# A change to a kernel

A Trainium2 kernel in Tile for eight cores. Each change is traced through the code before it is run; then its result is given, and at the end why.

## The inputs

From the reference program:

~~~python
kernel_name = 'mk_audio_tower_d1_tok_audfeat1024_r4_4cb25a'
~~~

The reference program's inputs, by name, type and shape, before any split over the cores:

~~~text
x: bfloat16 [32, 375, 256]
L0_tok_Wv: bfloat16 [256, 256]
L0_tok_bv: bfloat16 [256]
L0_tok_Wo: bfloat16 [256, 256]
L0_tok_bo: bfloat16 [256]
L0_tok_decay_w: bfloat16 [32]
L0_attn_wq: bfloat16 [256, 256]
L0_attn_bq: bfloat16 [256]
L0_attn_wk: bfloat16 [256, 256]
L0_attn_bk: bfloat16 [256]
L0_attn_wv: bfloat16 [256, 256]
L0_attn_bv: bfloat16 [256]
L0_attn_wo: bfloat16 [256, 256]
L0_attn_bo: bfloat16 [256]
L0_ffn_router_w: bfloat16 [256, 16]
L0_ffn_wg_r: bfloat16 [16, 256, 64]
L0_ffn_wu_r: bfloat16 [16, 256, 64]
L0_ffn_wd_r: bfloat16 [16, 64, 256]
L0_ffn_wg_s: bfloat16 [2, 256, 128]
L0_ffn_wu_s: bfloat16 [2, 256, 128]
L0_ffn_wd_s: bfloat16 [2, 128, 256]
~~~

## The kernel

This version passes the check below.

~~~python
import concourse.bass as bass
import concourse.tile as tile
from concourse import mybir
F32 = mybir.dt.float32
BF = mybir.dt.bfloat16
HF = mybir.dt.float16
ALU = mybir.AluOpType
ACTF = mybir.ActivationFunctionType
NS = 4
T = 376
TP = 384
D = 256
NH = 16
def input_shard_spec():
    return {"x": (("core_a", "core_b", "hbm"), None, None)}
def kernel(tc, ins, outs):
    nc = tc.nc
    out = outs[0]
    x = ins["x"]
    def col2(ap):
        return ap.rearrange("(k p) -> p k", p=128)
    wz_d = nc.dram_tensor("wz_scratch", [1, 288], BF)
    comb_d = [nc.dram_tensor(f"comb_scratch{s}", [16, TP], BF) for s in range(NS)]
    with (
        tc.sbuf_pool(name="const", bufs=1) as cp,
        tc.sbuf_pool(name="seq", bufs=1) as sp,
        tc.sbuf_pool(name="work", bufs=2) as wp,
        tc.psum_pool(name="psc", bufs=2) as psc,
        tc.psum_pool(name="pgu", bufs=3) as pgu,
        tc.psum_pool(name="ppv", bufs=1) as ppv,
        tc.psum_pool(name="pmm", bufs=2) as pmm,
    ):
        ident = cp.tile([128, 128], BF, name="ident")
        nc.gpsimd.memset(ident[:], 0.0)
        nc.gpsimd.affine_select(out=ident[:], in_=ident[:], compare_op=ALU.not_equal, fill=1.0, base=0,
                                pattern=[[-1, 128]], channel_multiplier=1)
        identh = cp.tile([128, 128], HF, name="identh")
        nc.vector.tensor_copy(identh[:], ident[:])
        zrow = cp.tile([1, 288], BF, name="zrow")
        nc.vector.memset(zrow[:], 0.0)
        nc.sync.dma_start(out=wz_d[:, 127:159], in_=ins["L0_tok_decay_w"][:].rearrange("(o n) -> o n", o=1))
        nc.sync.dma_start(out=wz_d[:, 0:127], in_=zrow[0:1, 0:127])
        nc.sync.dma_start(out=wz_d[:, 159:288], in_=zrow[0:1, 159:288])
        xs = []
        for s in range(NS):
            xt = sp.tile([128, 3, D], BF, name=f"x{s}")
            xs.append(xt)
        def load_x(s, eng):
            eng.dma_start(out=xs[s][:, 0:2, :], in_=x[s, 0:256, :].rearrange("(c p) d -> p c d", p=128))
            eng.dma_start(out=xs[s][0:119, 2, :], in_=x[s, 256:375, :])
        def wload(name, src, shape, eng):
            t = cp.tile(shape, BF, name=name)
            eng.dma_start(out=t[:], in_=src)
            return t
        kp = "(k p) n -> p k n"
        wo_t = wload("wot", ins["L0_tok_Wo"][:, :].rearrange(kp, p=128), [128, 2, D], nc.scalar)
        wv_t = wload("wvt", ins["L0_tok_Wv"][:, :].rearrange(kp, p=128), [128, 2, D], nc.scalar)
        load_x(0, nc.sync)
        wbc = cp.tile([128, 32], BF, name="wbc")
        nc.gpsimd.dma_start(out=wbc[:], in_=ins["L0_tok_decay_w"][:].rearrange("(o n) -> o n", o=1).broadcast_to([128, 32]))
        hk = cp.tile([128, 160], BF, name="hk")
        nc.sync.dma_start(out=hk[:], in_=bass.AP(wz_d, 0, [[1, 128], [1, 160]]))
        def cload(name, src):
            t = cp.tile([128, 2], BF, name=name)
            nc.gpsimd.dma_start(out=t[:], in_=col2(src), allow_slow_non_contiguous=True)
            return t
        bv_t = cload("bvt", ins["L0_tok_bv"][:])
        bo_t = cp.tile([128, D], BF, name="bot")
        nc.gpsimd.dma_start(out=bo_t[:], in_=ins["L0_tok_bo"][:].rearrange("(o n) -> o n", o=1).broadcast_to([128, D]))
        wq = wload("wq", ins["L0_attn_wq"][:, :].rearrange(kp, p=128), [128, 2, D], nc.sync)
        wk = wload("wk", ins["L0_attn_wk"][:, :].rearrange(kp, p=128), [128, 2, D], nc.sync)
        wv = wload("wv", ins["L0_attn_wv"][:, :].rearrange(kp, p=128), [128, 2, D], nc.sync)
        bq = cload("bq", ins["L0_attn_bq"][:])
        bk = cload("bk", ins["L0_attn_bk"][:])
        bva = cload("bva", ins["L0_attn_bv"][:])
        bo_a = cp.tile([128, D], BF, name="boa")
        nc.gpsimd.dma_start(out=bo_a[:], in_=ins["L0_attn_bo"][:].rearrange("(o n) -> o n", o=1).broadcast_to([128, D]))
        load_x(1, nc.sync)
        wo = wload("wo", ins["L0_attn_wo"][:, :].rearrange(kp, p=128), [128, 2, D], nc.sync)
        rw = wload("rw", ins["L0_ffn_router_w"][:, :].rearrange(kp, p=128), [128, 2, 16], nc.sync)
        load_x(2, nc.sync)
        load_x(3, nc.sync)
        wg = cp.tile([128, 2, 1280], BF, name="wg")
        wu = cp.tile([128, 2, 1280], BF, name="wu")
        wd = cp.tile([128, 10, D], BF, name="wd")
        for t, r, sh in ((wg, "L0_ffn_wg_r", "L0_ffn_wg_s"), (wu, "L0_ffn_wu_r", "L0_ffn_wu_s")):
            for k in range(2):
                nc.sync.dma_start(
                    out=t[:, k, 1024:1280].rearrange("p (n m) -> p n m", m=128),
                    in_=ins[sh][:, 128 * k:128 * (k + 1), :].rearrange("n p m -> p n m"))
                nc.sync.dma_start(
                    out=t[:, k, 0:1024].rearrange("p (e m) -> p e m", m=64),
                    in_=ins[r][:, 128 * k:128 * (k + 1), :].rearrange("e p m -> p e m"))
        nc.sync.dma_start(out=wd[:, 0:8, :], in_=ins["L0_ffn_wd_r"][:, :, :].rearrange("e m d -> (e m) d").rearrange("(c p) d -> p c d", p=128))
        nc.sync.dma_start(out=wd[:, 8:10, :], in_=ins["L0_ffn_wd_s"][:, :, :].rearrange("n p d -> p n d"))
        sel = cp.tile([16, 1024], BF, name="sel")
        nc.gpsimd.tensor_copy(sel[:].rearrange("p (e m) -> p e m", m=64), ident[0:16, 0:16].unsqueeze(2).broadcast_to([16, 16, 64]))
        mhalf = cp.tile([128, 3], F32, name="mhalf")
        nc.gpsimd.memset(mhalf[:], -0.5)
        band = cp.tile([128, 160], BF, name="band")
        nc.vector.tensor_copy(band[:], hk[:, ::-1])
        sumw = cp.tile([128, 1], F32, name="sumw")
        nc.vector.tensor_reduce(out=sumw[:], in_=wbc[:], axis=mybir.AxisListType.X, op=ALU.add)
        woT = cp.tile([128, 2, D], BF, name="woT")
        for jk in range(2):
            pt = pmm.tile([128, 512], F32, tag="mm", name="ps")
            ptb = pt[:].bitcast(BF)
            for ok in range(2):
                nc.tensor.transpose(ptb[:, 128 * ok:128 * ok + 128], wo_t[:, ok, 128 * jk:128 * jk + 128], ident[:])
            nc.vector.tensor_copy(woT[:, jk, :], ptb[:, 0:256])
        wc = cp.tile([128, 2, D], HF, name="wc")
        for ik in range(2):
            pt = pmm.tile([128, 512], F32, tag="mm", name="ps")
            for jk in range(2):
                nc.tensor.matmul(pt[:, 0:256], lhsT=wv_t[:, jk, 128 * ik:128 * ik + 128], rhs=woT[:, jk, :],
                                 start=(jk == 0), stop=(jk == 1))
            nc.vector.tensor_copy(wc[:, ik, :], pt[:, 0:256])
        bc = cp.tile([128, D], F32, name="bc")
        pt = pmm.tile([128, 512], F32, tag="mm", name="ps")
        for jk in range(2):
            nc.tensor.matmul(pt[:, 0:256], lhsT=bv_t[:, jk:jk + 1].broadcast_to([128, 128]), rhs=woT[:, jk, :],
                             start=(jk == 0), stop=(jk == 1))
        nc.vector.scalar_tensor_tensor(out=bc[:], in0=pt[:, 0:256], scalar=sumw[:], in1=bo_t[:], op0=ALU.mult, op1=ALU.add)
        boe = cp.tile([128, D], F32, name="boe")
        def make_boe():
            pt = pmm.tile([128, 512], F32, tag="mm", name="ps")
            for jk in range(2):
                nc.tensor.matmul(pt[:, 0:256], lhsT=bva[:, jk:jk + 1].broadcast_to([128, 128]), rhs=wo[:, jk, :],
                                 start=(jk == 0), stop=(jk == 1))
            nc.vector.tensor_tensor(out=boe[:], in0=pt[:, 0:256], in1=bo_a[:], op=ALU.add)
        bqf = cp.tile([128, 2], F32, name="bqf")
        bkf = cp.tile([128, 2], F32, name="bkf")
        nc.vector.tensor_copy(bqf[:], bq[:])
        nc.vector.tensor_copy(bkf[:], bk[:])
        mask8 = cp.tile([128, 8], F32, name="mask8")
        nc.gpsimd.memset(mask8[:], 1.0)
        nc.gpsimd.affine_select(out=mask8[:], in_=mask8[:], compare_op=ALU.is_ge, fill=0.0, base=0,
                                pattern=[[-16, 8]], channel_multiplier=1)
        nc.gpsimd.affine_select(out=mask8[:], in_=mask8[:], compare_op=ALU.is_ge, fill=0.0, base=15,
                                pattern=[[16, 8]], channel_multiplier=-1)
        kpad_all = sp.tile([128, NS, NH, TP], HF, name="kpad")
        vaug_all = sp.tile([128, NS, 3, NH, 17], HF, name="vaug")
        qT_all = sp.tile([128, NS, 2, TP], HF, name="qT")
        h_all = sp.tile([128, NS, 3, D], F32, name="h")
        kpads = [kpad_all[:, i] for i in range(NS)]
        vaugs = [vaug_all[:, i] for i in range(NS)]
        for i in range(NS):
            nc.gpsimd.memset(vaugs[i][:, :, :, 16:17], 1.0)
            if i:
                (nc.vector if i == 1 else nc.gpsimd).memset(kpads[i].bitcast(mybir.dt.uint32), 0)
        bounds = cp.tile([1, NS], F32, name="bounds")
        flag = cp.tile([1, 1], mybir.dt.int32, name="flag")
        st = [dict() for _ in range(NS)]
        def layernorm(src, dst, tagp):
            stats = wp.tile([128, 3, 6], F32, tag=tagp + "st", name="stats")
            mv = wp.tile([128, 3, 2], F32, tag=tagp + "mv", name="mv")
            rstd = wp.tile([128, 3], F32, tag=tagp + "rs", name="rstd")
            for m in range(3):
                nc.vector.bn_stats(out=stats[:, m, :], in_=src[:, m, :])
                nc.vector.bn_aggr(out=mv[:, m, :], in_=stats[:, m, :])
            nc.gpsimd.tensor_scalar(out=rstd[:], in0=mv[:, :, 1], scalar1=1e-5, scalar2=None, op0=ALU.add)
            nc.gpsimd.tensor_tensor(out=rstd[:], in0=rstd[:], in1=mhalf[:], op=ALU.pow)
            for m in range(3):
                nc.vector.tensor_scalar(out=dst[:, m, :], in0=src[:, m, :], scalar1=mv[:, m, 0:1],
                                        scalar2=rstd[:, m:m + 1], op0=ALU.subtract, op1=ALU.mult)
        def transpose_tiles(src, dst):
            pt = pmm.tile([128, 512], F32, tag="mm", name="ps")
            ptb = pt[:].bitcast(HF)[:, 0:2 * TP].rearrange("p (k t) -> p k t", k=2)
            for k in range(2):
                for m in range(3):
                    nc.tensor.transpose(ptb[:, k, 128 * m:128 * m + 128], src[:, m, 128 * k:128 * k + 128], identh[:])
            nc.scalar.copy(out=dst[:], in_=ptb)
        def add_boe(s):
            h = st[s]["h"]
            nc.gpsimd.tensor_tensor(out=h, in0=h, in1=boe[:].unsqueeze(1).broadcast_to([128, 3, D]), op=ALU.add)
        def phase_a(s):
            xt = xs[s]
            sT = wp.tile([128, 2, TP], HF, tag="sT", name="sT")
            for dk in range(2):
                pt = pgu.tile([128, 512], F32, tag="gu", name="ps")
                for m in range(3):
                    kk = 128 if m < 2 else 119
                    nc.tensor.matmul(pt[:, 128 * m:128 * m + 128], lhsT=xt[0:kk, m, 128 * dk:128 * dk + 128],
                                     rhs=band[0:kk, 0:128], start=True, stop=(m == 0))
                    if m:
                        nc.tensor.matmul(pt[:, 128 * m:128 * m + 32], lhsT=xt[:, m - 1, 128 * dk:128 * dk + 128],
                                         rhs=band[:, 128:160], start=False, stop=True)
                nc.scalar.copy(out=sT[:, dk, :], in_=pt[:, 0:TP])
            yield
            h = h_all[:, s]
            st[s]["h"] = h
            for m in range(3):
                pt = pmm.tile([128, 512], F32, tag="mm", name="ps")
                for dk in range(2):
                    nc.tensor.matmul(pt[:, 0:256], lhsT=sT[:, dk, 128 * m:128 * m + 128], rhs=wc[:, dk, :],
                                     start=(dk == 0), stop=(dk == 1))
                nc.vector.tensor_tensor(out=h[:, m, :], in0=pt[:, 0:256], in1=bc[:], op=ALU.add)
            xn = wp.tile([128, 3, D], HF, tag="xn", name="xn", bufs=3)
            yield
            layernorm(h, xn, "a")
            yield
            xnT = wp.tile([128, 2, TP], HF, tag="xT", name="xnT", bufs=3)
            transpose_tiles(xn, xnT)
            yield
            qT = qT_all[:, s]
            kT = wp.tile([128, 2, TP], HF, tag="kT", name="kT")
            kpad = kpads[s]
            for w_, b_, o_ in ((wk, bkf, kT), (wq, bqf, qT)):
                for hh in range(2):
                    pt = pgu.tile([128, 512], F32, tag="gu", name="ps")
                    for k in range(2):
                        nc.tensor.matmul(pt[:, 0:TP], lhsT=w_[:, k, 128 * hh:128 * hh + 128], rhs=xnT[:, k, :],
                                         start=(k == 0), stop=(k == 1))
                    if w_ is wq:
                        nc.scalar.activation(out=o_[:, hh, :], in_=pt[:, 0:TP], func=ACTF.Identity, bias=b_[:, hh:hh + 1])
                    else:
                        nc.vector.tensor_scalar(out=o_[:, hh, :], in0=pt[:, 0:TP], scalar1=b_[:, hh:hh + 1], scalar2=None, op0=ALU.add)
                    if w_ is wk:
                        for j in range(8):
                            if s == 0:
                                nc.vector.tensor_scalar(out=kpad[:, hh * 8 + j, :], in0=kT[:, hh, :], scalar1=mask8[:, j:j + 1],
                                                        scalar2=None, op0=ALU.mult)
                            else:
                                nc.sync.dma_start(out=kpad[16 * j:16 * j + 16, hh * 8 + j, :], in_=kT[16 * j:16 * j + 16, hh, :])
                    yield
            va = vaugs[s]
            for m in range(3):
                pt = pmm.tile([128, 512], F32, tag="mm", name="ps")
                for k in range(2):
                    nc.tensor.matmul(pt[:, 0:256], lhsT=xnT[:, k, 128 * m:128 * m + 128], rhs=wv[:, k, :],
                                     start=(k == 0), stop=(k == 1))
                nc.scalar.copy(out=va[:, m, :, 0:16], in_=pt[:, 0:256].rearrange("p (h e) -> p h e", e=16))
                yield
            qa = wp.tile([128, 2], F32, tag="qa", name="qa")
            ka = wp.tile([128, 2], F32, tag="ka", name="ka")
            AX = mybir.AxisListType.X
            nc.vector.tensor_reduce(out=qa[:], in_=qT, axis=AX, op=ALU.max, apply_absolute_value=True)
            nc.vector.tensor_reduce(out=ka[:], in_=kT[:], axis=AX, op=ALU.max, apply_absolute_value=True)
            nc.vector.tensor_tensor(out=qa[:], in0=qa[:], in1=ka[:], op=ALU.mult)
            pb = pmm.tile([128, 512], F32, tag="mm", name="ps")
            for hh in range(2):
                nc.tensor.matmul(pb[0:1, 8 * hh:8 * hh + 8], lhsT=qa[:, hh:hh + 1], rhs=mask8[:], start=True, stop=True)
            nc.vector.tensor_reduce(out=bounds[0:1, s:s + 1], in_=pb[0:1, 0:16], axis=AX, op=ALU.max)
            st[s].update(qT=qT, kpad=kpad, va=va)
            if s:
                add_boe(s)
            yield
        BLK = {(0, 0): 0, (0, 1): 1, (0, 2): 2, (1, 1): 3, (1, 2): 4, (2, 2): 5}
        def pv_stage(P, g, va, attn):
            pv = ppv.tile([128, 512], F32, tag="pv", name="pv")
            pvv = pv[:, 0:3 * 68].rearrange("p (m j e) -> p m j e", m=3, e=17)
            for j in range(4):
                for m in range(3):
                    for c in range(m + 1):
                        kk = 128 if c < 2 else 120
                        b = BLK[(c, m)]
                        nc.tensor.matmul(pvv[:, m, j, :], lhsT=P[0:kk, j, 128 * b:128 * b + 128],
                                         rhs=va[0:kk, c, 4 * g + j, :], start=(c == 0), stop=(c == m))
            rc = wp.tile([128, 3, 4], F32, tag="rc", name="rc")
            nc.vector.reciprocal(out=rc[:], in_=pvv[:, :, :, 16])
            nc.vector.tensor_tensor(out=attn[:, :, 64 * g:64 * g + 64].rearrange("p m (j e) -> p m j e", e=16),
                                    in0=pvv[:, :, :, 0:16], in1=rc[:].unsqueeze(3).broadcast_to([128, 3, 4, 16]), op=ALU.mult)
        def attention(s):
            qT, kpad, va = st[s]["qT"], st[s]["kpad"], st[s]["va"]
            attn = wp.tile([128, 3, D], HF, tag="attn", name="attn", bufs=2)
            st[s]["attn"] = attn
            for g in range(4):
                P = wp.tile([128, 4, 768], BF, tag="P", name="P", bufs=3)
                st[s]["P"] = P
                for j in range(4):
                    hd = 4 * g + j
                    hh = hd // 8
                    p0 = psc.tile([128, 512], F32, tag="sc", name="psc")
                    nc.tensor.matmul(p0[:, 0:384], lhsT=kpad[:, hd, 0:128], rhs=qT[:, hh, :], start=True, stop=True)
                    nc.scalar.activation(out=P[:, j, 0:384], in_=p0[:, 0:384], func=ACTF.Exp, scale=0.25)
                    p1 = psc.tile([128, 512], F32, tag="sc", name="psc")
                    nc.tensor.matmul(p1[:, 0:256], lhsT=kpad[:, hd, 128:256], rhs=qT[:, hh, 128:384], start=True, stop=True)
                    nc.tensor.matmul(p1[:, 256:384], lhsT=kpad[:, hd, 256:384], rhs=qT[:, hh, 256:384], start=True, stop=True)
                    nc.scalar.activation(out=P[:, j, 384:768], in_=p1[:, 0:384], func=ACTF.Exp, scale=0.25)
                    yield
                for b in (0, 3, 5):
                    blk = P[:, :, 128 * b:128 * b + 128]
                    nc.gpsimd.affine_select(out=blk, in_=blk, compare_op=ALU.is_ge, fill=0.0, base=0,
                                            pattern=[[0, 4], [1, 128]], channel_multiplier=-1)
                pv_stage(P, g, va, attn)
                yield
        def true_max_attention(s):
            one = bass.ds(s, 1)
            qT, kpad, va, h = (t[:, one].squeeze(1) for t in (qT_all, kpad_all, vaug_all, h_all))
            attn = wp.tile([128, 3, D], HF, tag="slow_at", name="attn", bufs=1)
            with tc.For_i(0, 2, 1) as hh, tc.For_i(0, 8, 1) as j:
                hd = hh * 8 + j
                P = wp.tile([128, 4, 768], BF, tag="P", name="P", bufs=3)
                for m in range(3):
                    n = 128 * (m + 1)
                    ps = pmm.tile([128, 512], F32, tag="mm", name="ps")
                    nc.tensor.matmul(ps[:, 0:n], lhsT=qT[:, bass.ds(hh, 1), 128 * m:128 * m + 128].squeeze(1),
                                     rhs=kpad[:, bass.ds(hd, 1), 0:n].squeeze(1), start=True, stop=True)
                    sc = wp.tile([128, TP], F32, tag="slow_sc", name="sc", bufs=1)
                    nc.vector.tensor_scalar(out=sc[:, 0:n], in0=ps[:, 0:n], scalar1=0.25, scalar2=None, op0=ALU.mult)
                    dg = sc[:, 128 * m:128 * m + 128]
                    nc.gpsimd.affine_select(out=dg, in_=dg, compare_op=ALU.is_ge, fill=-1e30, base=0,
                                            pattern=[[-1, 128]], channel_multiplier=1)
                    nm = wp.tile([128, 1], F32, tag="slow_nm", name="nm", bufs=1)
                    nc.vector.tensor_reduce(out=nm[:], in_=sc[:, 0:n], axis=mybir.AxisListType.X, op=ALU.max, negate=True)
                    Pq = wp.tile([128, TP], BF, tag="slow_p", name="Pq", bufs=1)
                    nc.scalar.activation(out=Pq[:, 0:n], in_=sc[:, 0:n], func=ACTF.Exp, bias=nm[:])
                    pt = pmm.tile([128, 512], F32, tag="mm", name="ps")
                    ptb = pt[:].bitcast(BF)
                    for c in range(m + 1):
                        nc.tensor.transpose(ptb[:, 128 * c:128 * c + 128], Pq[:, 128 * c:128 * c + 128], ident[:])
                    nc.vector.tensor_copy(P[:, m, 0:n], ptb[:, 0:n])
                pv = ppv.tile([128, 512], F32, tag="pv", name="pv")
                for m in range(3):
                    for c in range(m + 1):
                        kk = 128 if c < 2 else 120
                        nc.tensor.matmul(pv[:, 17 * m:17 * m + 17], lhsT=P[0:kk, m, 128 * c:128 * c + 128],
                                         rhs=va[0:kk, c, bass.ds(hd, 1), :].squeeze(1), start=(c == 0), stop=(c == m))
                pvv = pv[:, 0:51].rearrange("p (m e) -> p m e", e=17)
                rc = wp.tile([128, 3, 4], F32, tag="rc", name="rc")
                nc.vector.reciprocal(out=rc[:, :, 0], in_=pvv[:, :, 16])
                nc.vector.tensor_tensor(out=attn[:].rearrange("p m (h e) -> p m h e", e=16)[:, :, bass.ds(hd, 1), :].squeeze(2),
                                        in0=pvv[:, :, 0:16], in1=rc[:, :, 0:1].broadcast_to([128, 3, 16]), op=ALU.mult)
            aT = wp.tile([128, 2, TP], HF, tag="xT", name="aT", bufs=3)
            transpose_tiles(attn, aT)
            for m in range(3):
                pt = pmm.tile([128, 512], F32, tag="mm", name="ps")
                for k in range(2):
                    nc.tensor.matmul(pt[:, 0:256], lhsT=aT[:, k, 128 * m:128 * m + 128], rhs=wo[:, k, :],
                                     start=(k == 0), stop=(k == 1))
                nc.vector.tensor_tensor(out=h[:, m, :], in0=pt[:, 0:256], in1=h[:, m, :], op=ALU.add)
        def guard(started):
            bm = wp.tile([1, 1], F32, tag="bm", name="bm")
            nc.vector.tensor_reduce(out=bm[:], in_=bounds[:], axis=mybir.AxisListType.X, op=ALU.max)
            nc.vector.tensor_scalar(out=flag[:], in0=bm[:], scalar1=240.0, scalar2=None, op0=ALU.is_gt)
            fl = nc.values_load(flag[0:1, 0:1], min_val=0, max_val=1)
            with tc.If(fl > 0):
                with tc.For_i(0, NS, 1) as s:
                    true_max_attention(s)
                for s in range(NS):
                    nc.vector.memset(st[s]["va"][:, :, :, 0:16], 0.0)
                    nc.vector.memset(st[s]["qT"], 0.0)
                    if s in started:
                        nc.vector.memset(st[s]["attn"][:], 0.0)
                nc.vector.memset(st[started[-1]]["P"][:], 1.0)
        def post_a(s):
            attn, h = st[s]["attn"], st[s]["h"]
            aT = wp.tile([128, 2, TP], HF, tag="xT", name="aT", bufs=3)
            transpose_tiles(attn, aT)
            h2 = h
            for m in range(3):
                pt = pmm.tile([128, 512], F32, tag="mm", name="ps")
                for k in range(2):
                    nc.tensor.matmul(pt[:, 0:256], lhsT=aT[:, k, 128 * m:128 * m + 128], rhs=wo[:, k, :],
                                     start=(k == 0), stop=(k == 1))
                nc.vector.tensor_tensor(out=h2[:, m, :], in0=pt[:, 0:256], in1=h[:, m, :], op=ALU.add)
                yield
            xn = wp.tile([128, 3, D], HF, tag="xn", name="xn2", bufs=3)
            layernorm(h2, xn, "b")
            yield
            xT = wp.tile([128, 2, TP], HF, tag="xT", name="x2T", bufs=3)
            transpose_tiles(xn, xT)
            yield
            pr = pmm.tile([128, 512], F32, tag="mm", name="ps")
            for m in range(3):
                for k in range(2):
                    nc.tensor.matmul(pr[:, 16 * m:16 * m + 16], lhsT=xT[:, k, 128 * m:128 * m + 128], rhs=rw[:, k, :],
                                     start=(k == 0), stop=(k == 1))
            lg = wp.tile([128, 3, 16], F32, tag="lg", name="lg")
            nc.vector.tensor_copy(lg[:], pr[:, 0:48].rearrange("p (m e) -> p m e", e=16))
            yield
            mx = wp.tile([128, 3, 8], F32, tag="mx", name="mx")
            for m in range(3):
                nc.vector.max(out=mx[:, m, :], in_=lg[:, m, :])
            ex = wp.tile([128, 3, 16], F32, tag="ex", name="ex")
            nc.vector.tensor_tensor(out=ex[:], in0=lg[:], in1=mx[:, :, 0:1].broadcast_to([128, 3, 16]), op=ALU.subtract)
            nc.scalar.activation(out=ex[:], in_=ex[:], func=ACTF.Exp)
            Z = wp.tile([128, 3], F32, tag="Z", name="Z")
            nc.vector.tensor_reduce(out=Z[:], in_=ex[:], axis=mybir.AxisListType.X, op=ALU.add)
            mk = wp.tile([128, 3, 16], F32, tag="mk", name="mk")
            nc.vector.tensor_tensor(out=mk[:], in0=lg[:], in1=mx[:, :, 1:2].broadcast_to([128, 3, 16]), op=ALU.is_ge)
            nc.vector.tensor_tensor(out=mk[:], in0=mk[:], in1=ex[:], op=ALU.mult)
            S = wp.tile([128, 3], F32, tag="S", name="S")
            nc.vector.tensor_reduce(out=S[:], in_=mk[:], axis=mybir.AxisListType.X, op=ALU.add)
            nc.vector.scalar_tensor_tensor(out=S[:], in0=Z[:], scalar=1e-9, in1=S[:], op0=ALU.mult, op1=ALU.add)
            nc.vector.reciprocal(out=S[:], in_=S[:])
            cb = wp.tile([128, 3, 16], BF, tag="cb", name="cb")
            nc.vector.scalar_tensor_tensor(out=cb[:], in0=mk[:], scalar=1.0, in1=S[:].unsqueeze(2).broadcast_to([128, 3, 16]),
                                           op0=ALU.mult, op1=ALU.mult)
            yield
            pc = pmm.tile([128, 512], F32, tag="mm", name="ps")
            pcb = pc[:].bitcast(BF)
            for m in range(3):
                nc.tensor.transpose(pcb[0:16, 128 * m:128 * m + 128], cb[:, m, :], ident[:])
            cT = wp.tile([16, TP], BF, tag="cT", name="cT", bufs=1)
            nc.vector.tensor_copy(cT[:], pcb[0:16, 0:TP])
            cbB = wp.tile([128, 8, TP], BF, tag="cbB", name="cbB")
            if s == NS - 1:
                for c in range(8):
                    pb = psc.tile([128, 512], F32, tag="sc", name="psc")
                    nc.tensor.matmul(pb[:, 0:TP], lhsT=sel[:, 128 * c:128 * c + 128],
                                     rhs=cT[:], start=True, stop=True)
                    nc.scalar.copy(out=cbB[:, c, :], in_=pb[:, 0:TP])
            else:
                nc.sync.dma_start(out=comb_d[s][:, :], in_=cT[:])
                for e2 in range(2):
                    nc.sync.dma_start(out=cbB[64 * e2:64 * e2 + 64, :, :],
                                      in_=comb_d[s][:, :].rearrange("(c e) t -> e c t", e=2)[e2:e2 + 1, :, :].broadcast_to([64, 8, TP]))
            st[s].update(h2=h2, xT=xT, cbB=cbB)
            yield
        def ffn(s, silu):
            h2, xT, cbB = st[s]["h2"], st[s]["xT"], st[s]["cbB"]
            hT = wp.tile([128, 10, TP], BF, tag="hT", name="hT")
            for c in (8, 9, 0, 1, 2, 3, 4, 5, 6, 7):
                pg = pgu.tile([128, 512], F32, tag="gu", name="ps")
                for k in range(2):
                    nc.tensor.matmul(pg[:, 0:TP], lhsT=wg[:, k, 128 * c:128 * c + 128], rhs=xT[:, k, :], start=(k == 0), stop=(k == 1))
                pu = psc.tile([128, 512], F32, tag="sc", name="psc") if s == NS - 1 else pgu.tile([128, 512], F32, tag="gu", name="ps")
                for k in range(2):
                    nc.tensor.matmul(pu[:, 0:TP], lhsT=wu[:, k, 128 * c:128 * c + 128], rhs=xT[:, k, :], start=(k == 0), stop=(k == 1))
                th = wp.tile([128, TP], BF, tag="th", name="th", bufs=3)
                dst = hT[:, c, :]
                if silu:
                    nc.scalar.activation(out=th[:], in_=pg[:, 0:TP], func=ACTF.Silu)
                    nc.vector.tensor_tensor(out=dst, in0=th[:], in1=pu[:, 0:TP], op=ALU.mult)
                else:
                    nc.scalar.activation(out=th[:], in_=pg[:, 0:TP], func=ACTF.Tanh, scale=0.5)
                    sg = wp.tile([128, TP], BF, tag="sg", name="sg", bufs=3)
                    nc.vector.scalar_tensor_tensor(out=sg[:], in0=th[:], scalar=1.0, in1=pg[:, 0:TP], op0=ALU.add, op1=ALU.mult)
                    nc.vector.scalar_tensor_tensor(out=dst, in0=sg[:], scalar=0.5, in1=pu[:, 0:TP], op0=ALU.mult, op1=ALU.mult)
                if c < 8:
                    eng = nc.vector if silu or c % 2 == 0 else nc.gpsimd
                    eng.tensor_tensor(out=hT[:, c, :], in0=dst, in1=cbB[:, c, :], op=ALU.mult)
                yield
            o = xs[s]
            last = s == NS - 1
            for m in range(3):
                pt = pmm.tile([128, 512], F32, tag="mm", name="ps")
                for i, c in enumerate((8, 9, 0, 1, 2, 3, 4, 5, 6, 7)):
                    nc.tensor.matmul(pt[:, 0:256], lhsT=hT[:, c, 128 * m:128 * m + 128], rhs=wd[:, c, :], start=(i == 0), stop=(i == 9))
                nc.vector.tensor_tensor(out=o[:, m, :], in0=pt[:, 0:256], in1=h2[:, m, :], op=ALU.add)
                if last:
                    gather(s, o, m, m + 1)
                yield
            if not last:
                gather(s, o, 0, 3)
            if s % 2:
                cc_state["ctx"].__exit__(None, None, None)
                if not last:
                    open_cc(4)
        evs = [sp.tile([128, 8, 3, D], BF, name=f"every{i}") for i in range(2)]
        cc_state = {}
        def open_cc(sems):
            ctx = tc.collective(replica_groups=[list(range(8))], shared_outs=[e[:] for e in evs], sems=sems)
            cc_state["cc"] = ctx.__enter__()
            cc_state["ctx"] = ctx
        def gather(s, o, m0, m1):
            cc = cc_state["cc"]
            sem = cc.sems[s % 2 + m0]
            ev = evs[s % 2]
            src, dst = o[:, m0:m1, :], ev[:, :, m0:m1, :]
            inc = cc.remote_dma_broadcast_einops(dst, src, remote_sem=sem, repeat="R p m d -> S p R m d")
            cc.wait_inc(sem, inc, acquire=[dst])
            ov = out[:, :, :].rearrange("(r s) t d -> s r t d", s=NS)
            for m in range(m0, m1):
                n = min(128, T - 128 * m)
                nc.sync.dma_start(out=ov[s, :, 128 * m:128 * m + n, :].rearrange("r p d -> p r d"), in_=ev[0:n, :, m, :])
        def run(*gens):
            for g in gens:
                for _ in g:
                    pass
        def chain(*gens):
            for g in gens:
                yield from g
        def take(g, n):
            for _ in range(n):
                try:
                    next(g)
                except StopIteration:
                    return
                yield
        def weave(*pairs):
            live = [[g, n, 0] for g, n in pairs]
            while live:
                e = min(live, key=lambda z: z[2] / z[1])
                try:
                    next(e[0])
                    e[2] += 1
                except StopIteration:
                    live.remove(e)
        NA, NATT, NPA, NF = 12, 20, 8, 13
        open_cc(2)
        f = [ffn(s, s == NS - 1) for s in range(NS)]
        a0, a1 = attention(0), attention(1)
        pa1 = phase_a(1)
        pa0 = phase_a(0)
        run(take(pa0, 3))
        weave((pa0, 8), (take(pa1, 2), 3))
        make_boe()
        add_boe(0)
        weave((take(a0, 15), 15), (pa1, 9), (phase_a(2), 9), (phase_a(3), 8))
        run(a0)
        run(take(a1, 9))
        guard((0, 1))
        weave((a1, 11), (post_a(0), NPA))
        weave((attention(2), NATT), (f[0], NF), (post_a(1), 12))
        weave((attention(3), NATT), (f[1], NF), (post_a(2), 14))
        weave((f[2], NF), (post_a(3), 20))
        run(f[3])
~~~

## The check

Each version is built for the chip and then run in the instruction-level simulator with its race detector on. The run must end, and the outputs must be finite and agree with the reference within bounds. A version can fail by a data race, a semaphore race, a deadlock, NaN or inf, wrong values, a read of memory that it has not written, or a refusal by the build. The simulator fills memory that was never written with NaN and refuses most reads of bytes that still belong to an earlier tile. Tile gives a tile its slot at its first write; tiles of one tag take their slots in the order in which the code first writes them, while other ready work may be reordered; a deadlock over slots is found when the kernel is built.

## Change 1, to the kernel above

~~~diff
--- before.py
+++ after.py
@@ -410,35 +410,36 @@
             yield
         def ffn(s, silu):
             h2, xT, cbB = st[s]["h2"], st[s]["xT"], st[s]["cbB"]
-            hT = wp.tile([128, 10, TP], BF, tag="hT", name="hT")
+            hT = wp.tile([128, 10, T], BF, tag="hT", name="hT")
             for c in (8, 9, 0, 1, 2, 3, 4, 5, 6, 7):
                 pg = pgu.tile([128, 512], F32, tag="gu", name="ps")
                 for k in range(2):
-                    nc.tensor.matmul(pg[:, 0:TP], lhsT=wg[:, k, 128 * c:128 * c + 128], rhs=xT[:, k, :], start=(k == 0), stop=(k == 1))
+                    nc.tensor.matmul(pg[:, 0:T], lhsT=wg[:, k, 128 * c:128 * c + 128], rhs=xT[:, k, 0:T], start=(k == 0), stop=(k == 1))
                 pu = psc.tile([128, 512], F32, tag="sc", name="psc") if s == NS - 1 else pgu.tile([128, 512], F32, tag="gu", name="ps")
                 for k in range(2):
-                    nc.tensor.matmul(pu[:, 0:TP], lhsT=wu[:, k, 128 * c:128 * c + 128], rhs=xT[:, k, :], start=(k == 0), stop=(k == 1))
-                th = wp.tile([128, TP], BF, tag="th", name="th", bufs=3)
+                    nc.tensor.matmul(pu[:, 0:T], lhsT=wu[:, k, 128 * c:128 * c + 128], rhs=xT[:, k, 0:T], start=(k == 0), stop=(k == 1))
+                th = wp.tile([128, T], BF, tag="th", name="th", bufs=3)
                 dst = hT[:, c, :]
                 if silu:
-                    nc.scalar.activation(out=th[:], in_=pg[:, 0:TP], func=ACTF.Silu)
-                    nc.vector.tensor_tensor(out=dst, in0=th[:], in1=pu[:, 0:TP], op=ALU.mult)
+                    nc.scalar.activation(out=th[:], in_=pg[:, 0:T], func=ACTF.Silu)
+                    nc.vector.tensor_tensor(out=dst, in0=th[:], in1=pu[:, 0:T], op=ALU.mult)
                 else:
-                    nc.scalar.activation(out=th[:], in_=pg[:, 0:TP], func=ACTF.Tanh, scale=0.5)
-                    sg = wp.tile([128, TP], BF, tag="sg", name="sg", bufs=3)
-                    nc.vector.scalar_tensor_tensor(out=sg[:], in0=th[:], scalar=1.0, in1=pg[:, 0:TP], op0=ALU.add, op1=ALU.mult)
-                    nc.vector.scalar_tensor_tensor(out=dst, in0=sg[:], scalar=0.5, in1=pu[:, 0:TP], op0=ALU.mult, op1=ALU.mult)
+                    nc.scalar.activation(out=th[:], in_=pg[:, 0:T], func=ACTF.Tanh, scale=0.5)
+                    sg = wp.tile([128, T], BF, tag="sg", name="sg", bufs=3)
+                    nc.vector.scalar_tensor_tensor(out=sg[:], in0=th[:], scalar=1.0, in1=pg[:, 0:T], op0=ALU.add, op1=ALU.mult)
+                    nc.vector.scalar_tensor_tensor(out=dst, in0=sg[:], scalar=0.5, in1=pu[:, 0:T], op0=ALU.mult, op1=ALU.mult)
                 if c < 8:
                     eng = nc.vector if silu or c % 2 == 0 else nc.gpsimd
-                    eng.tensor_tensor(out=hT[:, c, :], in0=dst, in1=cbB[:, c, :], op=ALU.mult)
+                    eng.tensor_tensor(out=hT[:, c, :], in0=dst, in1=cbB[:, c, 0:T], op=ALU.mult)
                 yield
             o = xs[s]
             last = s == NS - 1
             for m in range(3):
+                n = min(128, T - 128 * m)
                 pt = pmm.tile([128, 512], F32, tag="mm", name="ps")
                 for i, c in enumerate((8, 9, 0, 1, 2, 3, 4, 5, 6, 7)):
-                    nc.tensor.matmul(pt[:, 0:256], lhsT=hT[:, c, 128 * m:128 * m + 128], rhs=wd[:, c, :], start=(i == 0), stop=(i == 9))
-                nc.vector.tensor_tensor(out=o[:, m, :], in0=pt[:, 0:256], in1=h2[:, m, :], op=ALU.add)
+                    nc.tensor.matmul(pt[0:n, 0:256], lhsT=hT[:, c, 128 * m:128 * m + n], rhs=wd[:, c, :], start=(i == 0), stop=(i == 9))
+                nc.vector.tensor_tensor(out=o[0:n, m, :], in0=pt[0:n, 0:256], in1=h2[0:n, m, :], op=ALU.add)
                 if last:
                     gather(s, o, m, m + 1)
                 yield
@@ -498,11 +499,10 @@
         weave((pa0, 8), (take(pa1, 2), 3))
         make_boe()
         add_boe(0)
-        weave((take(a0, 15), 15), (pa1, 9), (phase_a(2), 9), (phase_a(3), 8))
+        weave((take(a0, 9), 9), (pa1, 16), (phase_a(2), 16), (phase_a(3), 15))
+        guard((0,))
         run(a0)
-        run(take(a1, 9))
-        guard((0, 1))
-        weave((a1, 11), (post_a(0), NPA))
+        weave((a1, NATT), (post_a(0), 14))
         weave((attention(2), NATT), (f[0], NF), (post_a(1), 12))
         weave((attention(3), NATT), (f[1], NF), (post_a(2), 14))
         weave((f[2], NF), (post_a(3), 20))
~~~

### Trace

1. Hunks in diff order.
- `ffn`: `hT`, `th` and `sg` shrink from 384 to 376 columns. The `pg`/`pu` matmuls, activations and vector ops run on `0:T`, and `xT` and `cbB` are read at `0:T`. Tags touched: hT, th, sg, gu, sc.
- The down projection gets `n = min(128, T - 128 * m)`. `lhsT`, `pt`, `o` and `h2` are cut to n rows. `gather` is unchanged.
- Schedule: `take(a0, 15)` becomes `take(a0, 9)` and the weights become 9/16/16/15. `guard((0,))` now comes before `run(a0)`, `run(take(a1, 9))` goes, and a1 is woven whole with `post_a(0)`.

2. Gate and up shapes. For c = 8, `pg[:, 0:376]` is 376 fp32 = 1504 bytes, inside one 2 KiB bank. The moving operand `xT[:, k, 0:T]` was fully written by `transpose_tiles` (`scalar.copy(out=dst[:]...)` covers 384). Start and stop fall at k = 0 and k = 1, so `first_mm` still opens each group. `th`, `sg` and `dst` are all 376 wide, matching `pg[:, 0:T]` and `pu[:, 0:T]`. `cbB[:, c, 0:T]` lies inside the 384 written columns. Each vector op has one PSUM input; the gpsimd multiply reads `hT` and `cbB`, both in SBUF. Chunk c of `hT` starts at 752·c bytes, a multiple of 2, so bf16 alignment holds. Nothing breaks here.

3. Down projection. m = 0 gives n = 128 with columns 0:128. m = 1 gives n = 128 with columns 128:256. m = 2 gives n = min(128, 120) = 120 with columns 256:376, exactly the end of `hT`. All ten chunks are written before they are read. `pt[0:120, 0:256]` is written by all ten matmuls and read back on the same 120 rows. The Trainium skill says bits are set per 32-partition quadrant, so rows 120 to 127 get a bit without data. The vector add reads only `pt[0:n]`, so PSUM holds no unwritten read.

4. The result `o`. The add writes `o[0:n, m, :]`: 128, 128 and 120 rows. `o = xs[s]`, a `[128, 3, D]` tile from a bufs=1 pool, allocated once. Who else writes chunk 2? `load_x` writes `xs[s][:, 0:2, :]` and `xs[s][0:119, 2, :]`. The union over chunk 2 is therefore rows 0:120. No memset touches `xs`. Partitions 120 to 127 of chunk 2 have no writer left, whereas the earlier full-height add wrote them.

5. Who reads those rows? `phase_a` takes `xt[0:kk, m, ...]` with kk = 119 for m = 2, and its second matmul reads chunk m - 1, at most 1. Both are clean. In `gather`, `src, dst = o[:, m0:m1, :], ev[:, :, m0:m1, :]` takes all 128 partitions. For s = 0 the call is `gather(s, o, 0, 3)`, so chunk 2 is in the source. For s = 3 the third call is `gather(s, o, 2, 3)`, again all 128 rows. So `remote_dma_broadcast_einops` reads 8 partitions × 256 bf16 that were never written, in every sequence. They hold the simulator's NaN fill.

6. Does the unwritten part reach an output? The store is `in_=ev[0:n, :, m, :]` with n = 120 for m = 2, so rows 120:128 of `ev` stay on chip. The output values are thus not touched, and a wrong-value failure does not follow. The read itself is still a read of memory without a writer, which the check names. Whether the simulator tests the source of a remote copy is not shown in the printed lines.

7. Weave of the phases. `phase_a` has 12 yields; pa1 has 2 done. pa1's last `kT` read is its 10th woven step, while phase 3's first `kT` write is its 5th. With `kT` at bufs=2, that write waits for pa1's `kT`. Phase 3's two K tiles may hold two of the three gu slots, leaving one for pa1 and phase 2 queries; those need nothing from phase 3's `kT`. Its V copies use pmm and do not read `kT`, so pa1's `pb` can get a slot. At phase 3's 5th step pa1 has completed 5 woven steps under both weightings (4/8 against 1/9 steps, 4/15 against 1/16). No cycle is found.

8. `guard((0,))`. Does everything it names exist? The weave runs every phase to its end, so all four `bounds` columns and each `va` and `qT` are set. `take(a0, 9)` ends after the fourth head of g = 1 (5 + 4), so `st[0]["P"]` is the g = 1 tile with all its heads written and its `affine_select` not yet issued. `st[0]["attn"]` exists. `boe` was already added to all `h`. If the branch is taken, P becomes 1.0, `va` columns 0:16 become zero and the ones column stays, so later attention gives 0. The attn written by g = 0 is cleared. The branch's own P tile finds a slot among three, with only g = 1 live. This hunk closes.

9. After the guard. `run(a0)` completes groups 1 to 3. a1 starts fresh, with zeroed `qT` and `va` in the slow case. The tag attn has bufs=2 and holds a0 and a1. `post_a(0)` has 8 yields and uses pmm, while a1 uses psc and ppv, so the new weight 14 only changes interleaving. `attention(2)` needs attn of a0 released; `post_a(0)` is exhausted by then. No wait is lost.

10. Weighing. The schedule and narrowed tiles hold up. The one fault is certain on every schedule: the broadcast in `gather` reads partitions 120 to 127 of chunk 2 of `xs[s]`, which nothing writes after `o[0:n, m, :]`. It is first met when f[0] gathers. Because the stray rows are never stored, a pass remains possible if the remote copy's source is not checked; NaN seen on the way is the other alternative. The forecast is a read of unwritten memory.

Verdict before the run: it reads memory that it has not written, or goes out of bounds (chance of passing: 27 in 100).

### Result

The version read memory that it had not written, or went out of bounds.

~~~text
concourse.bass_interp.WorkerFailure: Worker process crashed during simulation: 6 (exit code 1)
Worker 6 raised RuntimeError: Attempt to read data for sbuf tensor x0_127 (id: 9) accessed memory that's partially uninitialized
~~~

## Trying a fix

Step 5 found this: `x0_127` names the tile `x0`, whose unwritten rows 120:128 of chunk 2 `gather(s, o, 0, 3)` reads; worker 6 reports it. Clearing chunk 2 of every `xs` tile before its load supplies the writer and leaves both narrowed arithmetic and broadcast counts intact.

~~~diff
--- before.py
+++ after.py
@@ -45,4 +45,5 @@
         for s in range(NS):
             xt = sp.tile([128, 3, D], BF, name=f"x{s}")
+            nc.vector.memset(xt[:, 2, :], 0.0)
             xs.append(xt)
         def load_x(s, eng):
~~~

Each memset starts at partition 0 and covers all of chunk 2. `load_x` then overwrites rows 0:119 and `ffn` rows 0:120, leaving finite zeros in 120:128 for both forms of `gather`. Tile orders these overlapping writes. No tile, slot or semaphore is added. The remaining risk is a fault in the new weave or early `guard`, hidden by the first error; steps 7 to 9 support both, so a pass is likely. Chance of passing: 88 in 100.

The patched version passed the check.

The patched version passed (not run on a chip): with the padding rows written, the new weave and the earlier `guard` passed too, though no run tested either alone. The patch mainly quiets the check, since the padding still travels and no store takes it. The chunk 2 loads now wait for the `memset`. Another place to mend, not tried, is `gather`, with a send of its own for chunk 2 that takes only `n` rows.

## Why change 1 failed

The rule that decides the case, that every byte of a `repeat=` broadcast's source must have been written, comes from the check and the message. In the passing kernel the full-height add into `o[:, m, :]` wrote the padding rows before the send.

By the code a chip's outputs would not be harmed (not run): stale rows would reach `ev`, but the store takes `ev[0:n, ...]`. Only the checker objects.

The trace in hindsight. The forecast was right: steps 4 and 5 found the fault before the run. Step 6 left open whether the source of a remote copy is tested: here it is, as a read of unwritten memory, so the NaN alternative in step 10 did not come first. The counts in step 7 (5 woven steps under both weightings, 12 yields) and step 9 (8 yields) recount correctly. The failing run got past the build, which bears out step 7's finding of no cycle over slots, and the patched version ran to its end. Step 2 is wrong in one detail: "Each vector op has one PSUM input" does not hold for the multiply by `cbB`, which also runs on `nc.vector` for even c below 8, and for every c below 8 with `silu`, and reads only SBUF. The limit is at most one PSUM input, so its conclusion stands. Step 1 is wrong in saying that `lhsT` is cut to n rows: `hT[:, c, 128 * m:128 * m + n]` keeps all its partitions and is cut to n columns, as step 3 has it. Its list of tags also leaves out `mm`, the tag of the trimmed `pt`.

To carry over. When a change trims the rows that an operation writes, follow the same tile to every later reader that still takes the dropped rows, here the source slice of a remote broadcast, and check that the tile's writers together still cover all that it reads.
